# A change to a kernel

A Trainium2 kernel in Tile. Each change is traced through the code before it is run; then its result is given, and at the end why.

## The inputs

The reference program's inputs, by name, type and shape:

~~~text
x: float32 [4, 1024, 256]
ctx_1024: float32 [4, 154, 256]
L0_attn_norm_w: float32 [256]
L0_attn_in_proj_w: float32 [256, 1024]
L0_attn_A_proj_w: float32 [512, 512]
L0_attn_A_proj_b: float32 [512]
L0_attn_A_base: float32 [16]
L0_attn_B_proj_w: float32 [512, 16]
L0_attn_C_proj_w: float32 [512, 16]
L0_attn_D: float32 [512]
L0_attn_out_proj_w: float32 [512, 256]
L0_xattn_Wq: float32 [256, 256]
L0_xattn_bq: float32 [256]
L0_xattn_Wk: float32 [256, 256]
L0_xattn_bk: float32 [256]
L0_xattn_Wv: float32 [256, 256]
L0_xattn_bv: float32 [256]
L0_xattn_Wo: float32 [256, 256]
L0_xattn_bo: float32 [256]
L0_ffn_ln1_g: float32 [256]
L0_ffn_ln1_b: float32 [256]
L0_ffn_ln2_g: float32 [256]
L0_ffn_ln2_b: float32 [256]
L0_ffn_Wq: float32 [256, 256]
L0_ffn_bq: float32 [256]
L0_ffn_Wk: float32 [256, 256]
L0_ffn_bk: float32 [256]
L0_ffn_Wv: float32 [256, 256]
L0_ffn_bv: float32 [256]
L0_ffn_Wo: float32 [256, 256]
L0_ffn_bo: float32 [256]
L0_ffn_Wr: float32 [256, 8]
L0_ffn_br: float32 [8]
L0_ffn_e_w1: float32 [8, 256, 1024]
L0_ffn_e_b1: float32 [8, 1024]
L0_ffn_e_w2: float32 [8, 1024, 256]
L0_ffn_e_b2: float32 [8, 256]
~~~

## The kernel

This version passes the check below. Parts that the changes do not touch are left out, as marked.

~~~python
from contextlib import ExitStack
import concourse.bass as bass
import concourse.tile as tile
from concourse import mybir
from concourse._compat import with_exitstack
from concourse.masks import make_causal_mask, make_identity
F32 = mybir.dt.float32
BF16 = mybir.dt.bfloat16
AF = mybir.ActivationFunctionType
ALU = mybir.AluOpType
AX = mybir.AxisListType
PSUM = bass.MemoryType.PSUM
P = 128
B, T, D = 4, 1024, 256
NT = B * T // P
TB = T // P
DIN, NS = 512, 16
LC, LV = 16, 4
S = 154
SK = S // 2
H, HD = 16, 16
HP = 32
HV = HD + 1
WV = (H - 1) * HV + HP
LEAD = 3
NCH = H * HP // P
E, FF = 8, 1024
EPS_LN, EPS_RMS = 1e-5, 1e-6
MASK = -1e30
BLK = 512
NJ = BLK // P
NC = BLK // LC
NTOK = B * T
XW = 260
TOPK = 2
MB = 256
MJ = MB // P
NB = (TOPK * NTOK + E * (MB - 1)) // MB
NOWHERE = float(1 << 24)
# ... lines 40 to 42 left out
def decoder_layer(ctx: ExitStack, tc: tile.TileContext, out: bass.AP, a: dict):
    nc = tc.nc
    xf = a["x"].rearrange("b (t p) d -> p (b t) d", p=P)
    of = out.rearrange("b (t p) d -> p (b t) d", p=P)
    const = ctx.enter_context(tc.tile_pool(name="const", bufs=1))
    small = ctx.enter_context(tc.tile_pool(name="small", bufs=2))
    xs = const.tile([P, NT, D], F32, name="xs")
    for b in range(B):
        nc.sync.dma_start(out=xs[:, b * TB : (b + 1) * TB, :], in_=xf[:, b * TB : (b + 1) * TB, :])
    ident = const.tile([P, P], F32, name="ident")
# ... lines 53 to 61 left out
    below = const.tile([P, P], BF16, name="below")
    nc.gpsimd.memset(below, 1.0)
    nc.gpsimd.affine_select(
        out=below, in_=below, compare_op=ALU.is_ge, fill=0.0, base=-1, pattern=[[1, P]], channel_multiplier=-1
    )
    ones = const.tile([P, P], BF16, name="ones")
    nc.vector.memset(ones, 1.0)
    tok_i = const.tile([P, NT], I32, name="tok_i")
    nc.gpsimd.iota(tok_i, pattern=[[P, NT]], base=0, channel_multiplier=1)
    tok = const.tile([P, NT], F32, name="tok")
    nc.vector.tensor_copy(tok, tok_i)
    first_i = const.tile([P, E], I32, name="first_i")
    nc.gpsimd.iota(first_i, pattern=[[NTOK, E]], base=0, channel_multiplier=0)
    free = const.tile([P, E], F32, name="free")
    nc.vector.tensor_copy(free, first_i)
    slot0 = const.tile([P, E], F32, name="slot0")
    nc.vector.tensor_copy(slot0, first_i)
    dram = ctx.enter_context(tc.tile_pool(name="dram", bufs=1, space=bass.MemoryType.DRAM))
    routed = dram.tile([E * NTOK, XW], F32, name="routed")
# ... lines 81 to 90 stand in the diff
            nc.gpsimd.dma_start(out=rv[:, r0 : r0 + rows, :], in_=zero.to_broadcast([P, rows, XW]))
    with tc.tile_pool(name="fill", bufs=1) as fp:
        eb1 = fp.tile([P, E, FF // P], F32, name="eb1")
        with nc.allow_non_contiguous_dma(reason="biases once"):
            nc.sync.dma_start(out=eb1, in_=a["L0_ffn_e_b1"].rearrange("e (f p) -> p e f", p=P))
            nc.sync.dma_start(out=b1s.rearrange("e p f -> p e f"), in_=eb1)
    def rstd(out_, var, eps):
        nc.vector.tensor_scalar(out_, var, eps, None, ALU.add)
        return nc.gpsimd.tensor_tensor(out_, out_, minus_half[:, : out_.shape[1]], ALU.pow)
    def stats(src, n, tag):
        mv = small.tile([P, n, 2], F32, tag=f"mv_{tag}", name=f"mv_{tag}")
        for j in range(n):
            st = small.tile([P, 6], F32, tag="bnst", name="bnst", bufs=4)
# ... lines 104 to 106 left out
    def norm(dst, src, n, tag):
        mv = stats(src, n, tag)
        r = small.tile([P, n], F32, tag=f"r_{tag}", name=f"r_{tag}")
        rstd(r, mv[:, :, 1], EPS_LN)
        for j in range(n):
            nc.vector.tensor_scalar(
                dst[:, j, :], src[:, j, :], mv[:, j, 0:1], r[:, j : j + 1], ALU.subtract, ALU.mult
            )
    def merge(*lists):
        at = [((i + 0.5) / len(x), k, i) for k, x in enumerate(lists) for i in range(len(x))]
        for _, k, i in sorted(at):
            lists[k][i]()
    def bits(t):
        return t.rearrange("p c (a b k f) -> p c a b k f", a=2, b=2, f=4)
    def halves(t, h):
        if h == 1:
            v = t.rearrange("p c (g f) -> p (c g) f", f=2)
            return [(v[:, :, x : x + 1], v[:, :, x : x + 1]) for x in range(2)]
        if h == 2:
            v = t.rearrange("p c (g e f) -> p (c g) e f", e=2, f=2)
            return [(v[:, :, x, :], v[:, :, x, 1:2]) for x in range(2)]
        v = t.rearrange("p c (a b k f) -> p (c a) b k f", a=2, b=2, f=4)
# ... lines 129 to 134 stand in the diff
        ps_t = ss.enter_context(tc.tile_pool(name="s_pst", bufs=2, space=PSUM))
        ps_z = ss.enter_context(tc.tile_pool(name="s_psz", bufs=1, space=PSUM))
        def wload(name, shape, src):
            t = wp.tile(shape, F32, name=name)
            nc.scalar.dma_start(out=t, in_=src)
# ... lines 140 to 144 left out
        w_bc = wp.tile([P, 4, 2 * NS], F32, name="w_bc")
# ... lines 146 to 148 left out
        w_o = wload("w_o", [P, 4, D], a["L0_attn_out_proj_w"].rearrange("(k p) n -> p k n", p=P))
        powers = []
        for i in range(2):
            pw = wp.tile([P, LC + 1], F32, name=f"pw{i}")
            col = wp.tile([P, 1], F32, name=f"abase{i}")
# ... lines 154 to 163 left out
        for _ in range(4):
# ... lines 165 to 184 left out
        back = wp.tile([P, 8, LC], F32, name="back")
        for x in range(LC):
            nc.vector.tensor_scalar(back[:, :, x], mine, powers[1][:, LC - 1 - x : LC - x], None, ALU.mult)
        ps = ps_t.tile([P, BLK], F32, tag="tp", name="ps_until")
# ... lines 189 to 202 left out
        same = wp.tile([P, P // 4, 4], F32, name="same")
        nc.vector.tensor_copy(same, fours.unsqueeze(2).to_broadcast([P, P // 4, 4]))
        same = same.rearrange("p g f -> p (g f)")
# ... lines 206 to 208 left out
        carry = wp.tile([P, 4, NS], F32, name="carry")
        def prepare(blk):
            xb = xs[:, blk * NJ : (blk + 1) * NJ, :]
            u = pp.tile([P, NJ, D], F32, tag="u", name="u", bufs=1)
# ... lines 213 to 217 left out
            def normed():
                norm(u, xb, NJ, "s1")
                nc.vector.tensor_add(xb, xb, u)
                mv = stats(u, NJ, "s2")
                ms = small.tile([P, NJ], F32, tag="ms", name="ms")
                nc.vector.tensor_mul(ms, mv[:, :, 0], mv[:, :, 0])
                nc.vector.tensor_add(ms, ms, mv[:, :, 1])
# ... lines 225 to 231 stand in the diff
                tp = ps_p.tile([P, BLK], F32, tag="pp", name="tp")
                for j in range(NJ):
                    nc.tensor.transpose(tp[:, j * P : (j + 1) * P], u[:, j, k * P : (k + 1) * P], ident)
                nc.scalar.mul(
                    xnT[:, k, :].rearrange("p (a k f) -> p k a f", a=4, f=4),
                    tp.rearrange("p (k a f) -> p k a f", a=4, f=4), nw[:, k : k + 1],
                )
# ... lines 239 to 243 left out
            def both():
# ... lines 245 to 247 left out
                nc.scalar.copy(bc[:, 0, :], ps[: 2 * NS, :])
                nc.scalar.copy(
# ... lines 250 to 257 left out
            jobs = [normed] + [lambda k=k: turned(k) for k in range(2)] + [lambda c=c: inner(c) for c in range(8)]
            return (w, sz, p, bc), jobs + [both] + [lambda c=c: gate_of(c) for c in range(4)]
        def scan(blk, w, sz, p, bc):
# ... lines 261 to 267 left out
            jobs = []
            groups = {
# ... lines 270 to 292 left out
            def pairs():
                def mm(ps, at, n, lv, s, t):
# ... lines 295 to 318 left out
                ps = ps_t.tile([P, BLK], F32, tag="tp", name="ps_bt")
# ... lines 320 to 329 left out
            def turn_group(v, name):
                tp = ps_t.tile([P, BLK], F32, tag="tp", name="tp_" + name)
                for c in range(4):
                    nc.tensor.transpose(tp[:, c * P : (c + 1) * P], v(c), ident)
                t = sp.tile([P, BLK], F32, tag="turned", name=name, bufs=8)
# ... lines 335 to 395 left out
            def states(c):
# ... lines 397 to 408 left out
                gt = gates[c % 2]
# ... lines 410 to 423 left out
            def before(c2):
                z = ps_z.tile([P, 2, 4, NC * 4], F32, tag="z", name="z_s")
                for c in range(2):
                    for i in range(NJ):
                        at = slice(i * 32, (i + 1) * 32)
# ... lines 429 to 436 left out
            def gated(c2):
                if c2 == 0:
                    natural.append(sp.tile([P, 4, BLK], F32, tag="nat", name="y_nat"))
# ... lines 440 to 465 left out
        ready, jobs = prepare(0)
        for job in jobs:
            job()
        for blk in range(nblk):
            work = scan(blk, *ready)
            jobs = []
            if blk + 1 < nblk:
                ready, jobs = prepare(blk + 1)
            merge(work, jobs)
    top = ctx.enter_context(tc.tile_pool(name="top", bufs=1))
    gate = top.tile([P, NT, E], F32, name="gate")
    gsel = top.tile([P, NT, TOPK], F32, name="gsel")
    nsel = top.tile([P, NT], F32, name="nsel")
    g2 = top.tile([P, 2], F32, name="ln2_g")
    nc.sync.dma_start(out=g2, in_=a["L0_ffn_ln2_g"].rearrange("(k p) -> p k", p=P))
    b2 = top.tile([P, 2], F32, name="ln2_b")
    nc.sync.dma_start(out=b2, in_=a["L0_ffn_ln2_b"].rearrange("(k p) -> p k", p=P))
    scattered = {}
    def scatter(dma, to):
        for x in scattered.setdefault(to, []):
            tc.declare_no_dep(dma.ins, x, reason="rows of their own")
        scattered[to].append(dma.ins.name)
    with ExitStack() as ss:
        cp = ss.enter_context(tc.tile_pool(name="a_const", bufs=1))
        ap_ = ss.enter_context(tc.tile_pool(name="a_work", bufs=2))
# ... lines 491 to 496 stand in the diff
            return v[:, : H * i].rearrange("p (h i) -> p h i", i=i)[:, :, :HD]
        mpads = [cp.tile([P, NJ, 4, HP], F32, name=f"mpad{i}") for i in range(2)]
        for m in mpads:
            nc.gpsimd.memset(m, 0.0)
        qas = [cp.tile([P, BLK], F32, name=f"qa{i}") for i in range(12)]
        kTs = [cp.tile([P, NCH, T], F32, name=f"kT{i}") for i in range(2)]
        vss = [cp.tile([P, TB, WV], F32, name=f"vs{i}") for i in range(2)]
        def begun(i):
            nc.gpsimd.memset(vss[i], 1.0)
            for c in range(NCH):
                nc.vector.memset(kTs[i][:, c, :], 0.0)
                nc.vector.tensor_scalar(kTs[i][:, c, :], kTs[i][:, c, :], one16, None, ALU.add)
            for q in qas[8 * i : 8 * i + 8]:
                nc.gpsimd.memset(q, 0.0)
        turns = {"m": 0, "v": 0, "k": 0, "q": 0}
        def turn(which, of_):
# ... lines 513 to 519 stand in the diff
            got = []
            def get():
                if not got:
                    got.append(pool(shape, name))
                return got[0]
            return get
        class Weights:
            def __init__(self, name):
                def square(n):
                    w = cp.tile([P, 2, D], F32, tag=n, name=f"{name}_{n}")
                    nc.sync.dma_start(out=w, in_=a[f"{name}_{n}"].rearrange("(k p) n -> p k n", p=P))
                    return w
                def column(n):
                    v = cp.tile([P, 2], F32, tag=n, name=f"{name}_{n}")
                    nc.sync.dma_start(out=v, in_=a[f"{name}_{n}"].rearrange("(k p) -> p k", p=P))
                    return v
                def row(n):
                    w = cp.tile([P, D], F32, tag=n, name=f"{name}_{n}")
                    nc.sync.dma_start(out=w, in_=a[f"{name}_{n}"].partition_broadcast(P))
                    return w
                self.q, self.k, self.v, self.o = square("Wq"), square("Wk"), square("Wv"), square("Wo")
                self.bq, self.bk, self.bv, self.bo = column("bq"), column("bk"), row("bv"), row("bo")
        def transposed(dst, src, n, k, scale=None, bias=None):
            ps = mm_tile("tp")
# ... lines 544 to 550 stand in the diff
                )
        def project(dst, w, b, xT, c2):
            n = xT.shape[2]
            ps = mm_tile("proj")
            for k in range(2):
                nc.tensor.matmul(ps[:, :n], w[:, k, c2 * P : (c2 + 1) * P], xT[:, k, :], start=k == 0, stop=k == 1)
            t = ap_.tile([P, BLK], F32, tag="close", name="close", bufs=2)
            nc.scalar.activation(t[:, :n], ps[:, :n], AF.Identity, bias=b[:, c2 : c2 + 1])
            for h in range(8):
# ... lines 560 to 573 stand in the diff
            n_all = [sum(x for _, x in keys) if diag is None else (diag + j + 1) * P for j in range(NJ)]
            jobs = []
            twice = small.tile([P, NJ, 4], F32, tag="twice", name="twice") if max(n_all) > BLK else None
            def few(j0, pair):
                n = n_all[j0]
                ps = ps_s.tile([P, 2, BLK], F32, tag="sc", name="ps_max")
                for j in range(j0, j0 + 2):
                    for i in range(2):
                        r = slice((2 * pair + i) * HP, (2 * pair + i + 1) * HP)
                        nc.tensor.matmul(
                            ps[:, i, (j - j0) * n : (j - j0 + 1) * n], qT[r, j * P : (j + 1) * P], kT[r, c, :n],
                            start=True, stop=True,
                        )
                nc.vector.tensor_reduce(
                    m[:, j0 : j0 + 2, 2 * pair : 2 * pair + 2, HD].rearrange("p j i -> p i j"),
                    ps[:, :, : 2 * n].rearrange("p i (j n) -> p i j n", n=n), AX.X, ALU.max, negate=True,
                )
            def many(j, s0, pair):
# ... lines 592 to 599 left out
                if s1 == n:
                    x = ps[:, :, s1 - s0 - P : s1 - s0]
                    nc.vector.tensor_add(x, x, mask_qk.unsqueeze(1).to_broadcast([P, 2, P]))
                to = twice[:, j, 2 * pair : 2 * pair + 2] if s0 else m[:, j, 2 * pair : 2 * pair + 2, HD]
                nc.vector.tensor_reduce(to, ps[:, :, : s1 - s0], AX.X, ALU.max, negate=True)
            def put():
                if twice is not None:
                    nc.vector.tensor_tensor(m[:, :, :, HD], m[:, :, :, HD], twice, ALU.min)
                tp = mm_tile("shift")
                for j in range(NJ):
                    nc.tensor.transpose(tp[:, j * P : (j + 1) * P], m[:, j].rearrange("p g i -> p (g i)"), ident)
                shifted.append(ap_.tile([P, BLK], F32, tag="qs", name="qs", bufs=2))
                nc.vector.tensor_add(shifted[0], qT, tp)
            if diag is None:
                for j0 in range(0, NJ, 2):
                    for pair in (0, 1):
                        jobs.append(lambda j0=j0, pair=pair: few(j0, pair))
            else:
                parts = [(min(n - s0, BLK), j, s0) for j, n in enumerate(n_all) for s0 in range(0, n, BLK)]
                for _, j, s0 in sorted(parts, key=lambda x: (-x[0], x[1])):
# ... lines 620 to 626 stand in the diff
            if kt == 0:
                o.append(ps_o.tile([P, BLK], F32, tag="o", name="ps_o"))
            for g in range(4):
                nc.tensor.matmul(
                    o[0][g * HP : (g + 1) * HP, off:],
                    vs[:n, kt, (4 * c + g) * HV : (4 * c + g) * HV + HP],
# ... lines 633 to 640 stand in the diff
            def logits(kt, pair):
                k0, n = keys[kt]
                off = 0 if diag is None else max(0, kt - diag) * P
                cut = diag is not None and kt >= diag
                if pair == 0:
                    waiting.append((unit, kt, n, off, []))
                ps = ps_s.tile([P, 2, BLK], F32, tag="sc", name="ps_exp")
                for i in range(2):
                    r = slice((2 * pair + i) * HP, (2 * pair + i + 1) * HP)
                    nc.tensor.matmul(ps[:n, i, off:], kT[r, c, k0 : k0 + n], shifted[0][r, off:], start=True, stop=True)
                pt = ap_.tile([P, 2, BLK], F32, tag="pt", name="pt", bufs=5)
                nc.scalar.activation(pt[:n, :, off:], ps[:n, :, off:], AF.Exp, scale=HD**-0.5)
                if cut:
                    x = pt[:n, :, off : off + P]
                    nc.gpsimd.affine_select(
                        out=x, in_=x, compare_op=ALU.is_ge, fill=0.0, base=0,
                        pattern=[[0, 2], [1, P]], channel_multiplier=-1,
                    )
                waiting[-1][4].append(pt)
            return [lambda kt=kt, pair=pair: logits(kt, pair) for kt in used for pair in range(2)]
        def joined(oT, res):
            on = lazy(late, [P, NJ, D], "on")
            def back(j):
                tp = mm_tile("back")
                for c in range(NCH):
                    nc.tensor.transpose(tp[:, c * P : (c + 1) * P], oT[c][:, j * P : (j + 1) * P], ident)
                th = tp.rearrange("p (h i) -> p h i", i=HP)
                rec = small.tile([P, H, 1], F32, tag="rec", name="rec")
                nc.vector.reciprocal(rec, th[:, :, HD : HD + 1])
# ... lines 670 to 681 stand in the diff
            return t
        g1, b1 = (
            wload(n, [P, 2], a[f"L0_ffn_{n}"].rearrange("(k p) -> p k", p=P)) for n in ("ln1_g", "ln1_b")
        )
        wr = wload("Wr", [P, 2, E], a["L0_ffn_Wr"].rearrange("(k p) e -> p k e", p=P))
# ... lines 687 to 738 stand in the diff
                    grp.units.append((
                        largest(qTs[c], kT, c, keys, None, shifted),
                        weighing(shifted, kT, vs, c, keys, None, oT, after if c == NCH - 1 else []),
                    ))
            return grp
        def route(blk, xb, vb):
            tl = slice(blk * NJ, (blk + 1) * NJ)
            us = [lazy(late, [P, NJ, XW], f"row{i}") for i in range(TOPK)]
            hb = lazy(late, [P, 2, BLK], "hb")
            sel = small.tile([P, NJ, E], BF16, tag="sel", name="sel")
            jobs = []
            def rows():
                u = us[0]()
                norm(u[:, :, :D], vb, NJ, "h2")
                nc.sync.dma_start(out=plain.rearrange("(n p) d -> p n d", p=P)[:, tl, :], in_=u[:, :, :D])
                nc.gpsimd.tensor_copy(us[1]()[:, :, :D], u[:, :, :D])
# ... lines 755 to 787 stand in the diff
                nc.tensor.matmul(
                    ps[:, NJ * E : 2 * NJ * E], ones, sel.rearrange("p j e -> p (j e)"), start=True, stop=True
                )
                slot = small.tile([P, NJ, E], F32, tag="slot", name="slot")
                for j in range(NJ):
                    nc.vector.tensor_add(slot[:, j, :], ps[:, j * E : (j + 1) * E], free)
                    nc.vector.tensor_add(free, free, ps[:, (NJ + j) * E : (NJ + j + 1) * E])
                nc.vector.tensor_reduce(nsel[:, tl], sel, AX.X, ALU.add)
                off = small.tile([P, NJ, E], F32, tag="off", name="off")
                nc.vector.tensor_scalar(off, sel, -BIG, BIG, ALU.mult, ALU.add)
                for i in range(TOPK):
                    at = small.tile([P, NJ, E], F32, tag=f"at{i}", name=f"at{i}")
                    nc.vector.tensor_tensor(at, slot, off, (ALU.add, ALU.subtract)[i])
                    place = small.tile([P, NJ], F32, tag=f"place{i}", name=f"place{i}")
                    nc.vector.tensor_reduce(place, at, AX.X, (ALU.min, ALU.max)[i])
                    for j in range(NJ):
                        nc.vector.scalar_tensor_tensor(
                            at[:, j, :], at[:, j, :], place[:, j : j + 1], gate[:, blk * NJ + j, :], ALU.is_equal, ALU.mult
                        )
                    nc.vector.tensor_reduce(gsel[:, tl, i], at, AX.X, ALU.add)
                    place_i = small.tile([P, NJ], I32, tag=f"place_i{i}", name=f"place_i{i}")
                    nc.vector.tensor_copy(place_i, place)
                    for j in range(NJ):
                        scatter(
                            nc.gpsimd.indirect_dma_start(
                                out=routed, out_offset=bass.IndirectOffsetOnAxis(ap=place_i[:, j : j + 1], axis=0),
                                in_=us[i]()[:, j, :], in_offset=None,
                                bounds_check=E * NTOK - 1, oob_is_err=False,
# ... lines 816 to 866 stand in the diff
                    grp.units.append((
                        largest(qTs[half][c], kT, c, keys, half * NJ, shifted),
# ... lines 869 to 878 stand in the diff
        search = [(u, job) for u, ((jobs, _), _) in enumerate(units) for job in jobs]
# ... lines 880 to 921 stand in the diff
            ps = ps_1.tile([P, n], F32, tag="ps1", name="ps1")
            for k in range(2):
                nc.tensor.matmul(ps, w1[:, k, f * P : (f + 1) * P], hT[:, k, :], start=k == 0, stop=k == 1)
            nc.scalar.activation(mid[:, f, :], ps, AF.Gelu, bias=bias[:, f : f + 1])
# ... lines 926 to 929 left out
    with ExitStack() as ss:
        rp = ss.enter_context(tc.tile_pool(name="r_tab", bufs=1))
        most = rp.tile([P, 1], F32, name="most")
        nc.vector.tensor_reduce(most, nsel, AX.X, ALU.max)
# ... lines 934 to 936 left out
        with tc.tile_pool(name="r_ps", bufs=1, space=PSUM) as rps:
# ... lines 938 to 948 left out
        begun = rp.tile([P, E, NTOK // MB], F32, name="begun")
# ... lines 950 to 978 left out
        with tc.If(many == 0) as branch:
            with ExitStack() as sb:
                wp = sb.enter_context(tc.tile_pool(name="e_w", bufs=2))
                mp = sb.enter_context(tc.tile_pool(name="e_mid", bufs=2))
                ps_t = sb.enter_context(tc.tile_pool(name="e_pst", bufs=2, space=PSUM))
# ... lines 984 to 999 left out
                before = None
                sb.enter_context(tc.manual_schedule(engines={mybir.EngineType.SP}))
                for n in range(NB):
# ... lines 1003 to 1010 left out
                    bias = wp.tile([P, FF // P], F32, tag="bias", name="bias")
                    nc.sync.dma_start(out=bias, in_=b1s[bass.ds(e, 1)].rearrange("e p f -> p (e f)"))
                    to = mp.tile([P, MJ], I32, tag="to", name="to")
                    nc.vector.tensor_copy(to, xr[:, :, D])
                    hT = mp.tile([P, 2, MB], F32, tag="hT", name="hT")
                    for k in range(2):
                        ps = ps_t.tile([P, MB], F32, tag="tp", name="tp")
# ... lines 1018 to 1023 left out
                    before = (mid, w2, to)
# ... lines 1025 to 1036 left out
        with branch.Else():
            with ExitStack() as sb:
                wp = sb.enter_context(tc.tile_pool(name="d_w", bufs=1))
                mp = sb.enter_context(tc.tile_pool(name="d_mid", bufs=2))
# ... lines 1041 to 1053 left out
                for e in range(E):
# ... lines 1055 to 1058 left out
                    bias = wp.tile([P, FF // P], F32, tag="bias", name="bias")
# ... lines 1060 to 1070 left out
_OUT = ((B, T, D), "float32")
def kernel(**inputs):
# ... lines 1073 to 1081 left out
    shape, dtype = _OUT
# ... lines 1083 to 1087 left out
~~~

## The check

Each version is built for the chip and then run in the instruction-level simulator with its race detector on. The run must end, and the outputs must be finite and agree with the reference within bounds. A version can fail by a data race, a semaphore race, a deadlock, NaN or inf, wrong values, a read of memory that it has not written, or a refusal by the build. The simulator fills memory that was never written with NaN and refuses most reads of bytes that still belong to an earlier tile. Tile gives a tile its slot at its first write; tiles of one tag take their slots in the order in which the code first writes them, while other ready work may be reordered; a deadlock over slots is found when the kernel is built.

## Change 1, to the kernel above

~~~diff
--- before.py
+++ after.py
@@ -81,10 +81,7 @@
     plain = dram.tile([NTOK, D], F32, name="plain")
     parts = dram.tile([TOPK * NTOK, D], F32, name="parts")
     b1s = dram.tile([E, P, FF // P], F32, name="b1s")
-    zero = const.tile([P, 1, XW], F32, name="zero")
-    nc.gpsimd.memset(zero, 0.0)
-    nc.gpsimd.memset(zero[:, :, D : D + 1], NOWHERE)
-    def fill():
+    def fill(zero):
         rows = 16
         rv = routed.rearrange("(p r) w -> p r w", p=P)
         for r0 in range(0, E * NTOK // P, rows):
@@ -129,6 +126,9 @@
         return [(v[:, :, x], v[:, :, x, :, 3:4]) for x in range(2)]
     with ExitStack() as ss:
         wp = ss.enter_context(tc.tile_pool(name="s_w", bufs=1))
+        zero = wp.tile([P, 1, XW], F32, name="zero")
+        nc.gpsimd.memset(zero, 0.0)
+        nc.gpsimd.memset(zero[:, :, D : D + 1], NOWHERE)
         pp = ss.enter_context(tc.tile_pool(name="s_prep", bufs=2))
         sp = ss.enter_context(tc.tile_pool(name="s_scan", bufs=1))
         ps_p = ss.enter_context(tc.tile_pool(name="s_psp", bufs=4, space=PSUM))
@@ -225,7 +225,7 @@
                 after = rstd(ms, ms, EPS_RMS)
                 if blk == 0:
                     with tc.issue_after(after.ins):
-                        fill()
+                        fill(zero)
                 for j in range(NJ):
                     nc.scalar.mul(u[:, j, :], u[:, j, :], ms[:, j : j + 1])
             def turned(k):
@@ -491,6 +491,7 @@
         ps_s = ss.enter_context(tc.tile_pool(name="a_pss", bufs=3, space=PSUM))
         ps_o = ss.enter_context(tc.tile_pool(name="a_pso", bufs=1, space=PSUM))
         ps_m = ss.enter_context(tc.tile_pool(name="a_psm", bufs=1, space=PSUM))
+        ss.enter_context(tc.manual_schedule(engines={mybir.EngineType.PE}))
         def mm_tile(name):
             return ps_m.tile([P, BLK], F32, tag="mm", name=name)
         def heads(v, i):
@@ -513,7 +514,9 @@
             turns[which] += 1
             return of_[(turns[which] - 1) % len(of_)]
         def early(shape, name):
-            return ap_.tile(shape, F32, tag="early", name=name, bufs=2)
+            return ap_.tile(shape, F32, tag="early", name=name, bufs=1)
+        def turned_over(shape, name):
+            return ap_.tile(shape, F32, tag="turned", name=name, bufs=1)
         def late(shape, name):
             return ap_.tile(shape, F32, tag="late", name=name, bufs=3)
         def lazy(pool, shape, name):
@@ -544,7 +547,7 @@
             for j in range(n):
                 nc.tensor.transpose(ps[:, j * P : (j + 1) * P], src[:, j, k * P : (k + 1) * P], ident)
             if scale is None:
-                nc.vector.tensor_copy(dst[:, k, :], ps[:, : n * P])
+                nc.scalar.copy(dst[:, k, :], ps[:, : n * P])
             else:
                 nc.vector.tensor_scalar(
                     dst[:, k, :], ps[:, : n * P], scale[:, k : k + 1], bias[:, k : k + 1], ALU.mult, ALU.add
@@ -560,14 +563,18 @@
                 nc.sync.dma_start(
                     out=dst(2 * c2 + h // 4)[h % 4 * HP : h % 4 * HP + HD, :], in_=t[h * HD : (h + 1) * HD, :n]
                 )
-        def values(dst, w, xT):
-            n = xT.shape[2]
+        def values(dst, w, xT, n):
             ps = mm_tile("vals")
-            for k in range(2):
-                nc.tensor.matmul(ps[:n, :D], xT[:, k, :], w.v[:, k, :], start=k == 0, stop=k == 1)
+            for i in range(2):
+                for k in range(2):
+                    nc.tensor.matmul(
+                        ps[:n, i * D : (i + 1) * D], xT[:, k, i * n : (i + 1) * n], w.v[:, k, :],
+                        start=k == 0, stop=k == 1,
+                    )
             nc.vector.tensor_add(
-                heads(dst, HV), ps[:n, :D].rearrange("p (h i) -> p h i", i=HD),
-                w.bv[:n, :].rearrange("p (h i) -> p h i", i=HD),
+                dst[:n, :, : H * HV].rearrange("p i (h x) -> p i h x", x=HV)[:, :, :, :HD],
+                ps[:n, :].rearrange("p (i h x) -> p i h x", i=2, x=HD),
+                w.bv[:n, :].rearrange("p (h x) -> p h x", x=HD).unsqueeze(1).to_broadcast([n, 2, H, HD]),
             )
         def largest(qT, kT, c, keys, diag, shifted):
             m = turn("m", mpads)
@@ -620,7 +627,7 @@
                     for pair in (0, 1):
                         jobs.append(lambda j=j, s0=s0, pair=pair: many(j, s0, pair))
             return jobs, put
-        waiting, side = [], []
+        waiting, ahead, behind = [], [], []
         def weigh():
             unit, kt, n, off, pts = waiting.pop(0)
             vs, c, last, oT, o, after = unit
@@ -633,8 +640,10 @@
                     pts[g // 2][:n, g % 2, off:], start=kt == 0, stop=kt == last,
                 )
             if kt == last:
-                nc.vector.tensor_copy(oT[c], o[0])
-                side[:0] = after
+                while len(behind) and behind[0].soon and c % NCH == 1:
+                    behind.pop(0).do()
+                nc.scalar.copy(oT[c], o[0])
+                behind.extend(after)
         def weighing(shifted, kT, vs, c, keys, diag, oT, after):
             used = [x for x in range(len(keys)) if diag is None or x < diag + NJ]
             unit = (vs, c, used[-1], oT, [], after)
@@ -670,12 +679,19 @@
                 nc.vector.tensor_mul(
                     on()[:, j, :].rearrange("p (h i) -> p h i", i=HD), th[:, :, :HD], rec.to_broadcast([P, H, HD])
                 )
-            return [lambda j=j: back(j) for j in range(NJ)] + [lambda k=k: transposed(res(), on(), NJ, k) for k in range(2)]
-        def output(w, res, j):
-            ps = mm_tile("wo")
-            for k in range(2):
-                nc.tensor.matmul(ps[:, :D], res[:, k, j * P : (j + 1) * P], w.o[:, k, :], start=k == 0, stop=k == 1)
-            return ps[:, :D]
+            jobs = [Job(lambda j=j: back(j), lag=2 if j == 0 else 1, soon=True) for j in range(NJ)]
+            return jobs + [Job(lambda k=k: transposed(res(), on(), NJ, k), lag=2 - k) for k in range(2)]
+        def outputs(w, res, to):
+            def two(j):
+                ps = mm_tile("wo")
+                for i in range(2):
+                    t = slice((j + i) * P, (j + i + 1) * P)
+                    for k in range(2):
+                        nc.tensor.matmul(
+                            ps[:, i * D : (i + 1) * D], res()[:, k, t], w().o[:, k, :], start=k == 0, stop=k == 1
+                        )
+                nc.vector.tensor_add(to[:, j : j + 2, :], to[:, j : j + 2, :], ps.rearrange("p (i d) -> p i d", i=2))
+            return [Job(lambda j=j: two(j), lag=2 if j == 0 else 1) for j in range(0, NJ, 2)]
         def wload(name, shape, src):
             t = cp.tile(shape, F32, name=name)
             nc.sync.dma_start(out=t, in_=src)
@@ -687,52 +703,63 @@
         br = wload("br", [P, E], a["L0_ffn_br"].partition_broadcast(P))
         eb2 = wload("e_b2", [E, D], a["L0_ffn_e_b2"])
         held = {}
+        routed_blocks = []
+        class Job:
+            def __init__(self, do, lag=1, mm=True, soon=False, block=-1):
+                self.do, self.lag, self.mm, self.soon, self.block = do, lag, mm, soon, block
         class Group:
             def __init__(self):
                 self.before, self.units = [], []
         def context(b):
             grp = Group()
-            cxT = lazy(early, [P, 2, S], "cxT")
+            cxT = lazy(turned_over, [P, 2, S], "cxT")
             kT = turn("k", kTs)
             vs = turn("v", vss)
-            cx = lazy(early, [SK, 2, D], "cx")
-            do = grp.before.append
+            cx = lazy(lambda shape, name: ap_.tile(shape, F32, tag="cx", name=name, bufs=1), [SK, 2, D], "cx")
+            def do(f, **kw):
+                grp.before.append(Job(f, **kw))
             if b == 0:
-                do(lambda: held.update(x=Weights("L0_xattn")))
-                do(lambda: begun(0))
+                do(lambda: held.update(x=Weights("L0_xattn")), mm=False)
+                do(lambda: begun(0), mm=False)
             if b == 1:
-                do(lambda: begun(1))
+                do(lambda: begun(1), mm=False)
             def load():
                 nc.sync.dma_start(out=cx(), in_=a["ctx_1024"][b].rearrange("(c p) d -> p c d", p=SK))
-            def turned(k):
+            def turned():
                 ps = mm_tile("cxT")
-                for i in range(2):
-                    nc.tensor.transpose(ps[:, i * SK : (i + 1) * SK], cx()[:, i, k * P : (k + 1) * P], ident[:SK, :SK])
-                nc.vector.tensor_copy(cxT()[:, k, :], ps[:, :S])
-            do(load)
-            for k in range(2):
-                do(lambda k=k: turned(k))
+                for k in range(2):
+                    for i in range(2):
+                        nc.tensor.transpose(
+                            ps[:, k * S + i * SK : k * S + (i + 1) * SK], cx()[:, i, k * P : (k + 1) * P], ident[:SK, :SK]
+                        )
+                nc.scalar.copy(cxT(), ps[:, : 2 * S].rearrange("p (k s) -> p k s", k=2))
+            def begin(u, xb):
+                norm(u(), xb, NJ, "x")
+                nc.gpsimd.tensor_add(xb, xb, held["x"].bo.unsqueeze(1).to_broadcast([P, NJ, D]))
+            do(load, mm=False)
+            us = [lazy(early, [P, NJ, D], "u") for _ in range(T // BLK)]
+            xbs = [xs[:, (b * (T // BLK) + half) * NJ : (b * (T // BLK) + half + 1) * NJ, :] for half in range(T // BLK)]
+            do(lambda: begin(us[0], xbs[0]), mm=False)
+            do(turned, lag=3 if b else 1)
             for c2 in range(2):
-                do(lambda c2=c2: project(lambda c: kT[:, c, :S], held["x"].k, held["x"].bk, cxT(), c2))
-            for i in range(2):
-                do(lambda i=i: values(vs[:SK, i, :], held["x"], cxT()[:, :, i * SK : (i + 1) * SK]))
+                do(lambda c2=c2: project(lambda c: kT[:, c, :S], held["x"].k, held["x"].bk, cxT(), c2), lag=2 - c2)
+            do(lambda: values(vs[:, :2, :], held["x"], cxT(), SK))
             for half in range(T // BLK):
-                blk = b * (T // BLK) + half
-                xb = xs[:, blk * NJ : (blk + 1) * NJ, :]
-                u = lazy(early, [P, NJ, D], "u")
-                uT = lazy(early, [P, 2, BLK], "uT")
+                xb, u = xbs[half], us[half]
+                uT = lazy(turned_over, [P, 2, BLK], "uT")
                 qTs = [turn("q", qas) for _ in range(NCH)]
                 oT = [ap_.tile([P, BLK], F32, tag="oT", name="oT", bufs=5) for _ in range(NCH)]
                 res = lazy(late, [P, 2, BLK], "res")
-                do(lambda u=u, xb=xb: norm(u(), xb, NJ, "x"))
+                if half:
+                    do(lambda u=u, xb=xb: begin(u, xb), mm=False)
                 for k in range(2):
-                    do(lambda u=u, uT=uT, k=k: transposed(uT(), u(), NJ, k))
+                    do(lambda u=u, uT=uT, k=k: transposed(uT(), u(), NJ, k), lag=3 if half and not k else 1)
                 for c2 in range(2):
-                    do(lambda uT=uT, qTs=qTs, c2=c2: project(lambda c: qTs[c], held["x"].q, held["x"].bq, uT(), c2))
-                do(lambda xb=xb: nc.gpsimd.tensor_add(xb, xb, held["x"].bo.unsqueeze(1).to_broadcast([P, NJ, D])))
-                def add(j, xb=xb, res=res):
-                    nc.vector.tensor_add(xb[:, j, :], xb[:, j, :], output(held["x"], res(), j))
-                after = joined(oT, res) + [lambda j=j, add=add: add(j) for j in range(NJ)]
+                    do(
+                        lambda uT=uT, qTs=qTs, c2=c2: project(lambda c: qTs[c], held["x"].q, held["x"].bq, uT(), c2),
+                        lag=2 - c2,
+                    )
+                after = joined(oT, res) + outputs(lambda: held["x"], res, xb)
                 keys = [(0, SK), (SK, SK)]
                 for c in range(NCH):
                     shifted = []
@@ -755,33 +782,44 @@
                 for i in range(TOPK):
                     nc.gpsimd.memset(us[i]()[:, :, D:], 0.0)
                     nc.gpsimd.tensor_scalar(us[i]()[:, :, D], tok[:, tl], float(i * NTOK), None, ALU.add)
-            def choose(j):
+            lg = small.tile([P, NJ, E], F32, tag="lg", name="lg")
+            gTs = [lazy(lambda shape, name: ap_.tile(shape, F32, tag="gT", name=name, bufs=1), [E, 2 * P], "gT") for _ in range(0, NJ, 2)]
+            def choose():
                 ps = mm_tile("router")
-                for k in range(2):
-                    nc.tensor.matmul(ps[:, :E], hb()[:, k, j * P : (j + 1) * P], wr[:, k, :], start=k == 0, stop=k == 1)
-                lg = small.tile([P, E], F32, tag="lg", name="lg")
-                nc.vector.tensor_add(lg, ps[:, :E], br)
-                best = small.tile([P, E], F32, tag="best", name="best")
-                nc.vector.max(best, lg)
-                low = small.tile([P, 1], F32, tag="low", name="low")
-                nc.vector.tensor_scalar_mul(low, best[:, 0:1], -1.0)
-                ex = small.tile([P, E], F32, tag="ex", name="ex")
-                nc.scalar.activation(ex, lg, AF.Exp, bias=low)
-                kept = small.tile([P, E], F32, tag="kept", name="kept")
-                nc.vector.scalar_tensor_tensor(kept, lg, best[:, 1:2], ex, ALU.is_ge, ALU.mult)
-                nc.vector.tensor_scalar(sel[:, j, :], lg, best[:, 1:2], None, ALU.is_ge)
-                total = small.tile([P, 1], F32, tag="total", name="total")
-                nc.vector.tensor_reduce(total, kept, AX.X, ALU.add)
+                for j in range(NJ):
+                    for k in range(2):
+                        nc.tensor.matmul(
+                            ps[:, j * E : (j + 1) * E], hb()[:, k, j * P : (j + 1) * P], wr[:, k, :],
+                            start=k == 0, stop=k == 1,
+                        )
+                nc.vector.tensor_add(
+                    lg, ps[:, : NJ * E].rearrange("p (j e) -> p j e", j=NJ), br.unsqueeze(1).to_broadcast([P, NJ, E])
+                )
+                best = small.tile([P, NJ, E], F32, tag="best", name="best")
+                for j in range(NJ):
+                    nc.vector.max(best[:, j, :], lg[:, j, :])
+                ex = small.tile([P, NJ, E], F32, tag="ex", name="ex")
+                nc.vector.tensor_sub(ex, lg, best[:, :, 0:1].to_broadcast([P, NJ, E]))
+                nc.scalar.activation(ex, ex, AF.Exp)
+                nc.vector.tensor_tensor(sel, lg, best[:, :, 1:2].to_broadcast([P, NJ, E]), ALU.is_ge)
+                kept = small.tile([P, NJ, E], F32, tag="kept", name="kept")
+                nc.vector.tensor_mul(kept, ex, sel)
+                total = small.tile([P, NJ, 1], F32, tag="total", name="total")
+                nc.vector.tensor_reduce(total[:, :, 0], kept, AX.X, ALU.add)
                 nc.vector.reciprocal(total, total)
-                gt = gate[:, blk * NJ + j, :]
-                nc.vector.tensor_scalar(gt, kept, total, None, ALU.mult)
+                nc.vector.tensor_mul(gate[:, tl, :], kept, total.to_broadcast([P, NJ, E]))
+            def turned(j, gT):
                 tp = mm_tile("gateT")
-                nc.tensor.transpose(tp[:E, :P], gt, ident)
-                gT = small.tile([E, P], F32, tag="gT", name="gT")
-                nc.vector.tensor_copy(gT, tp[:E, :P])
+                for i in range(2):
+                    nc.tensor.transpose(tp[:E, i * P : (i + 1) * P], gate[:, blk * NJ + j + i, :], ident)
+                nc.scalar.copy(gT(), tp[:E, : 2 * P])
+            def biases(j, gT):
                 ps = mm_tile("bias2")
-                nc.tensor.matmul(ps[:, :D], gT, eb2, start=True, stop=True)
-                nc.vector.tensor_add(xb[:, j, :], xb[:, j, :], ps[:, :D])
+                for i in range(2):
+                    nc.tensor.matmul(
+                        ps[:, i * D : (i + 1) * D], gT()[:, i * P : (i + 1) * P], eb2, start=True, stop=True
+                    )
+                nc.vector.tensor_add(xb[:, j : j + 2, :], xb[:, j : j + 2, :], ps.rearrange("p (i d) -> p i d", i=2))
             def places():
                 ps = mm_tile("ranks")
                 nc.tensor.matmul(ps[:, : NJ * E], below, sel.rearrange("p j e -> p (j e)"), start=True, stop=True)
@@ -816,51 +854,65 @@
                             ),
                             "routed",
                         )
-            jobs.append(rows)
+            jobs.append(Job(rows, mm=False))
             for k in range(2):
-                jobs.append(lambda k=k: transposed(hb(), us[0](), NJ, k, g2, b2))
-            for j in range(NJ):
-                jobs.append(lambda j=j: choose(j))
-            jobs.append(places)
+                jobs.append(Job(lambda k=k: transposed(hb(), us[0](), NJ, k, g2, b2), lag=1 if k else 3))
+            jobs.append(Job(choose, lag=2))
+            jobs.append(Job(places, lag=2))
+            for j in range(0, NJ, 2):
+                jobs.append(Job(lambda j=j: turned(j, gTs[j // 2]), lag=1 if j else 2))
+                jobs.append(Job(lambda j=j: biases(j, gTs[j // 2]), lag=2))
             return jobs
         def sequence(b):
             grp = Group()
-            do = grp.before.append
+            def do(f, **kw):
+                grp.before.append(Job(f, **kw))
             if b == 0:
-                do(lambda: held.update(f=Weights("L0_ffn")))
+                do(lambda: held.update(f=Weights("L0_ffn")), mm=False)
             v = [ap_.tile([P, NJ, D], F32, tag="v", name="v", bufs=4) for _ in range(T // BLK)]
             kT = turn("k", kTs)
             vs = turn("v", vss)
             qTs = []
-            for half in range(T // BLK):
+            us = [lazy(early, [P, NJ, D], "u") for _ in range(T // BLK)]
+            def begin(half):
                 blk = b * (T // BLK) + half
                 vb = v[half]
-                u = lazy(early, [P, NJ, D], "u")
-                hT = lazy(early, [P, 2, BLK], "hT")
+                norm(vb, xs[:, blk * NJ : (blk + 1) * NJ, :], NJ, "v")
+                norm(us[half](), vb, NJ, "h")
+                nc.gpsimd.tensor_add(vb, vb, held["f"].bo.unsqueeze(1).to_broadcast([P, NJ, D]))
+            do(lambda: begin(0), mm=False, block=(b - 2) * (T // BLK))
+            for half in range(T // BLK):
+                u = us[half]
+                hT = lazy(turned_over, [P, 2, BLK], "hT")
                 qs = [turn("q", qas) for _ in range(NCH)]
                 qTs.append(qs)
-                do(lambda vb=vb, blk=blk: norm(vb, xs[:, blk * NJ : (blk + 1) * NJ, :], NJ, "v"))
-                do(lambda vb=vb, u=u: norm(u(), vb, NJ, "h"))
                 for k in range(2):
-                    do(lambda u=u, hT=hT, k=k: transposed(hT(), u(), NJ, k, g1, b1))
+                    do(lambda u=u, hT=hT, k=k: transposed(hT(), u(), NJ, k, g1, b1), lag=1 if k or half else 4)
+                if half == 0:
+                    do(lambda: begin(1), mm=False, block=(b - 2) * (T // BLK) + 1)
                 to = slice(half * BLK, (half + 1) * BLK)
                 for c2 in range(2):
+                    do(
+                        lambda to=to, hT=hT, c2=c2: project(lambda c: kT[:, c, to], held["f"].k, held["f"].bk, hT(), c2),
+                        lag=2 - c2,
+                    )
                     do(lambda qs=qs, hT=hT, c2=c2: project(lambda c: qs[c], held["f"].q, held["f"].bq, hT(), c2))
-                    do(lambda to=to, hT=hT, c2=c2: project(lambda c: kT[:, c, to], held["f"].k, held["f"].bk, hT(), c2))
-                for j in range(NJ):
-                    do(lambda half=half, hT=hT, j=j: values(vs[:, half * NJ + j, :], held["f"], hT()[:, :, j * P : (j + 1) * P]))
-                do(lambda vb=vb: nc.gpsimd.tensor_add(vb, vb, held["f"].bo.unsqueeze(1).to_broadcast([P, NJ, D])))
+                for j in range(0, NJ, 2):
+                    do(
+                        lambda half=half, hT=hT, j=j: values(
+                            vs[:, half * NJ + j : half * NJ + j + 2, :], held["f"], hT()[:, :, j * P : (j + 2) * P], P
+                        )
+                    )
             for half in range(T // BLK):
                 blk = b * (T // BLK) + half
                 xb = xs[:, blk * NJ : (blk + 1) * NJ, :]
                 vb = v[half]
                 oT = [ap_.tile([P, BLK], F32, tag="oT", name="oT", bufs=5) for _ in range(NCH)]
                 res = lazy(late, [P, 2, BLK], "res")
-                def add(j, vb=vb, res=res):
-                    nc.vector.tensor_add(vb[:, j, :], vb[:, j, :], output(held["f"], res(), j))
-                after = joined(oT, res) + [lambda j=j, add=add: add(j) for j in range(NJ)]
-                after.append(lambda xb=xb, vb=vb: nc.gpsimd.tensor_add(xb, xb, vb))
+                after = joined(oT, res) + outputs(lambda: held["f"], res, vb)
+                after.append(Job(lambda xb=xb, vb=vb: nc.gpsimd.tensor_add(xb, xb, vb), mm=False))
                 after += route(blk, xb, vb)
+                after.append(Job(lambda: routed_blocks.append(blk), mm=False))
                 keys = [(x * P, P) for x in range(TB)]
                 for c in range(NCH):
                     shifted = []
@@ -869,10 +921,6 @@
                         weighing(shifted, kT, vs, c, keys, half * NJ, oT, after if c == NCH - 1 else []),
                     ))
             return grp
-        def merge(*lists):
-            at = [((i + 0.5) / len(x), k, i) for k, x in enumerate(lists) for i in range(len(x))]
-            for _, k, i in sorted(at):
-                lists[k][i]()
         groups = [context(b) for b in range(B)] + [sequence(b) for b in range(B)]
         units = [u for g in groups for u in g.units]
         firsts = [sum(len(g.units) for g in groups[:k]) for k in range(len(groups))]
@@ -880,42 +928,76 @@
         begins = [0]
         for (jobs, _), _ in units:
             begins.append(begins[-1] + len(jobs))
-        found, put = [0], [0]
+        found, put, now = [0], [0], [0]
+        last = {id(ahead): 0, id(behind): 0}
+        def may(job):
+            return len(routed_blocks) > job.block
+        def take(queue, mm):
+            if queue and now[0] - last[id(queue)] >= queue[0].lag and (mm or not queue[0].mm) and may(queue[0]):
+                job = queue.pop(0)
+                job.do()
+                last[id(queue)] = now[0]
+                return job.mm
+            return None
+        def fill(left):
+            mm = True
+            while True:
+                need = sum(max(1, x.lag) for x in ahead)
+                urgent = need + 2 >= left and not (behind and behind[0].soon)
+                order = (ahead, behind) if urgent else (behind, ahead)
+                done = None
+                for queue in order:
+                    done = take(queue, mm)
+                    if done is not None:
+                        break
+                if done is None:
+                    return
+                mm = mm and not done
         def put_until(u):
+            some = put[0] <= u
             while put[0] <= u:
                 units[put[0]][0][1]()
                 put[0] += 1
+            return some
+        def all_ahead():
+            while ahead:
+                while not may(ahead[0]):
+                    behind.pop(0).do()
+                ahead.pop(0).do()
         def find(upto):
+            some = False
             while found[0] < min(upto, len(search)):
                 u, job = search[found[0]]
                 if u in firsts:
-                    while side:
-                        side.pop(0)()
+                    all_ahead()
                 job()
                 found[0] += 1
-                while put[0] < len(units) and begins[put[0] + 1] + 2 <= found[0]:
-                    put_until(put[0])
-        side += groups[0].before
+                if put[0] < len(units) and begins[put[0] + 1] + 2 <= found[0]:
+                    some = put_until(put[0]) or some
+            return some
+        ahead += groups[0].before
         find(begins[1] + LEAD)
         for u, (_, weigh_jobs) in enumerate(units):
             if u in firsts:
                 g = firsts.index(u) + 1
-                side += groups[g].before if g < len(groups) else []
+                ahead += groups[g].before if g < len(groups) else []
                 limit = (firsts + [len(units) + 1])[g] - 1
             put_until(u)
             n, near, far = len(weigh_jobs), begins[min(u + 1, len(units))], begins[min(u + 2, len(units))]
             for k, job in enumerate(weigh_jobs):
                 job()
-                find(near - (near - far) * (k + 1) // n + LEAD)
+                now[0] += 1
+                some = find(near - (near - far) * (k + 1) // n + LEAD)
+                left = n - k + sum(len(units[x][1]) for x in range(u + 1, limit)) - LEAD
+                if not some:
+                    fill(left)
                 if k % 2 and len(waiting) > 1:
                     weigh()
-                steps = n - k + sum(len(units[x][1]) for x in range(u + 1, limit)) - LEAD
-                for _ in range(-(-len(side) // max(1, steps))):
-                    side.pop(0)()
+                    fill(left)
         while waiting:
             weigh()
-        for job in side:
-            job()
+        for job in behind:
+            job.do()
     def expert_block(w1, w2, bias, hT, n, mp, ps_1):
         mid = mp.tile([P, FF // P, n], F32, tag="mid", name="mid")
         for f in range(FF // P):
~~~

### Trace

1. Hunks in order.
 - `zero` moves from `const` to `s_w`, and `fill` takes it as an argument.
 - `manual_schedule(engines={PE})` is added in the attention stage.
 - Tag "early" goes from 2 slots to 1. New tags are "turned" (1), "cx" (1) and "gT" (1).
 - `transposed` copies on ScalarE.
 - `values` handles two key tiles per PSUM bank.
 - `side` splits into `ahead` and `behind`. `weigh` pops "soon" jobs, and `joined`/`outputs` return `Job`s with lags.
 - `context`, `route` and `sequence` are rebuilt around `Job`, and `choose` is batched.
 - The driver gets `now`, `last`, `may`, `take`, `fill(left)` and `all_ahead`.

2. Does the second `fill` shadow the first? Both live in `decoder_layer`. `normed` calls `fill(zero)` inside the scan stage, before `def fill(left)` executes, so the first binding is used. The two memsets write `zero` before that call. Removing the local `merge` is harmless, since the outer one stays and its only printed caller is the scan.

3. PSUM: `ps_s` is 3 x 2 banks, `ps_o` 1 and `ps_m` 1, which makes 8. `values` writes `ps[:n, i*D:(i+1)*D]`: 2 x 256 fp32 fill one bank. The i=0 group ends before i=1 sends its `start`. The PSUM page says such a start clears bits and leaves data, so the first half stays. `choose` (four groups of 8 columns) and `biases` follow the same order. `tensor_add` in `values` has one PSUM input; the bias is in SBUF. The GpSimd adds touch only SBUF.

4. Slots with "early" at 1: the order is u0 written, u0 transposed twice, then `begin` of u1, in both group kinds. "turned" runs cxT, both projects, `values`, then uT(0), its q projects, then uT(1). Each reader precedes the next first write in PE order. No cycle follows.

5. Could "oT" (5 slots) block PE? The copy at c=0 of the next half takes the fifth slot. At c=1, `while len(behind) and behind[0].soon and c % NCH == 1` forces the back jobs before the copy. This needs the older `after` list drained by then. In context halves its lags sum to 11 against 16 steps. For sequences they sum to about 29, against 32 steps of half 0 or 64 of half 1. It drains.

6. "v" has 4 slots. `begin(half)` of sequence 2 has block 0 or 1 and waits for `len(routed_blocks) > job.block`, so the old v is finished first. `lambda: routed_blocks.append(blk)` binds late, but only the length is read.

7. The fixed buffers `qas`, `kTs` and `vss` are different: they are rotated by hand with `turn`, and nothing versions them. Only the emission order of the code protects them. Four contexts take 32 turns, and 32 mod 12 = 8. Sequence 0 half 0 gets qas[8:12], half 1 qas[0:4]; sequence 1 half 0 gets qas[4:8], and its half 1 gets qas[8:12]. So sequence 1's last q projection overwrites sequence 0 half 0. When is it emitted?

8. The context case first. Steps count logits jobs since the group began. Context b+1 jobs go: load 1, begin 2, turned 5, k 7 and 8, values 9, transposes 10 and 11, q 13 and 14, begin 15, transposes 18 and 19, q 21 and 22. That last pair overwrites half 0 of context b, whose four units of 4 steps end at step 16. Every `put` of theirs is past. The vs write at 9 follows the last old `weigh`, at step 2. Safe. Sequence 0, emitted during context 3, writes its half 1 q no earlier than about step 19, also past 16.

9. Now sequence 1, emitted during sequence 0. It has no Weights job, and blocks -2 and -1 always pass `may`. Lags give: begin(0) 1; transposed (lag 4) 5, then 6; begin(1) 7; k 9, q 10, k 11, q 12; values 13, 14; half 1 transposed 15, 16; k (lag 2) 18, q 19, k 20, q with c2=1 at 21. Does `behind` delay this? Context 3's last list arrives at step 2: back 2, 3, 4, 5, transposed 7 and 8, outputs 10 and 11. It is empty by step 15. Until then two `fill(left)` calls per step let each queue emit one matmul job; a step with `some` set has one call, which falls on 7 (begin(1), `mm=False`, still allowed) and 15 (`behind` empty). `urgent` changes only the order of the queues; it never holds `ahead` back. So the emission at step 21 stands.

10. When does sequence 0 unit c=3 last read qas[11]? For diag 0, `n_all` is 128, 256, 384, 512: 4 parts x 2 pairs = 8 search jobs, and each unit has 4 x 2 = 8 logits. During the weighing of c=2 (steps 17 to 24) `find(near - (near - far) * (k + 1) // n + LEAD)` reaches near + (k+1) + 3. All 8 searches of c=3 are out at k+1=5, step 21, ahead of that step's fill. Its `put` needs `begins[put[0] + 1] + 2 <= found[0]`: (k+1)+3 >= 10, so k+1=7, step 23.

11. At step 21 `project` with c2=1 emits DMAs into `dst(2 * c2 + h // 4)`, that is qs[2] and qs[3], hence qas[10] and qas[11]. qas[10] was finished by its `put` at step 15. qas[11] is not: at step 23 `nc.vector.tensor_add(shifted[0], qT, tp)` reads it. Tile orders that read after the DMA, because the code writes it after, so there is no race, just the wrong operand. Heads 12 to 15 of batch 0, tokens 0 to 511, are weighed with queries of batch 1, tokens 512 to 1023, shifted by the maxima of the old queries.

12. Is this hidden for later sequences? For sequence 2, `begin(1)` waits for block 1 to be routed, late in sequence 1 half 0, and it stands before the projections, so its half 1 q comes far later. Only sequence 1 runs free.

13. Does it show? Four of sixteen heads for 512 tokens get another batch's queries. The rows written are 0 to 15 of each 32, so the shift row stays, and normalised inputs make the exponents moderate. The result is finite; the routing of those tokens may move too.

14. Space in pool `a_work`: "early" gives back 4 KiB; "turned" 4 KiB, "cx" 2 KiB and "gT" 1 KiB come in. The total cannot be formed from the printed lines.

15. Weighing: no build fault, cycle or unwritten read was found. The overwrite of qas[11] is fixed by emission order and holds on every schedule. The forecast is finite but wrong output.

Verdict before the run: it gives wrong values (chance of passing: 14 in 100).

### Result

The version passed the check.

## Why change 1 passed

A near version deadlocked:

~~~text
DeadlockException: Deadlock detected!
Tile v_4082 (needed by I-9650, InstTensorScalarPtr from kernel.py::109) is waiting for a slot of tag 'v' (without tag= or offset=, a tile's tag is its name) of pool 'a_work' (bufs=4); all of that tag's slots are held by v_4046, v_4063, v_4064, v_4081.
If the tiles on a line above must be live at the same time, raise bufs= for their tag or give some of them another tag.
  line 1161, in kernel: with tile.TileContext(nc) as tc:
~~~

From that version to this one (the hunks that bear on the fault; one other is left out):

~~~diff
--- before.py
+++ after.py
@@ -704,7 +704,8 @@
         eb2 = wload("e_b2", [E, D], a["L0_ffn_e_b2"])
         held = {}
+        routed_blocks = []
         class Job:
-            def __init__(self, do, lag=1, mm=True, soon=False):
-                self.do, self.lag, self.mm, self.soon = do, lag, mm, soon
+            def __init__(self, do, lag=1, mm=True, soon=False, block=-1):
+                self.do, self.lag, self.mm, self.soon, self.block = do, lag, mm, soon, block
         class Group:
             def __init__(self):
@@ -880,5 +881,5 @@
                 norm(us[half](), vb, NJ, "h")
                 nc.gpsimd.tensor_add(vb, vb, held["f"].bo.unsqueeze(1).to_broadcast([P, NJ, D]))
-            do(lambda: begin(0), mm=False)
+            do(lambda: begin(0), mm=False, block=(b - 2) * (T // BLK))
             for half in range(T // BLK):
                 u = us[half]
@@ -889,5 +890,5 @@
                     do(lambda u=u, hT=hT, k=k: transposed(hT(), u(), NJ, k, g1, b1), lag=1 if k or half else 4)
                 if half == 0:
-                    do(lambda: begin(1), mm=False)
+                    do(lambda: begin(1), mm=False, block=(b - 2) * (T // BLK) + 1)
                 to = slice(half * BLK, (half + 1) * BLK)
                 for c2 in range(2):
@@ -912,4 +913,5 @@
                 after.append(Job(lambda xb=xb, vb=vb: nc.gpsimd.tensor_add(xb, xb, vb), mm=False))
                 after += route(blk, xb, vb)
+                after.append(Job(lambda: routed_blocks.append(blk), mm=False))
                 keys = [(x * P, P) for x in range(TB)]
                 for c in range(NCH):
@@ -929,8 +931,9 @@
         found, put, now = [0], [0], [0]
         last = {id(ahead): 0, id(behind): 0}
+        def may(job):
+            return len(routed_blocks) > job.block
         def take(queue, mm):
-            if queue and now[0] - last[id(queue)] >= queue[0].lag and (mm or not queue[0].mm):
+            if queue and now[0] - last[id(queue)] >= queue[0].lag and (mm or not queue[0].mm) and may(queue[0]):
                 job = queue.pop(0)
-                print('LOG', now[0], 'ahead' if queue is ahead else 'behind', len(ahead), len(behind), job.do.__code__.co_firstlineno, nc.next_id() if hasattr(nc,'next_id') else '')
                 job.do()
                 last[id(queue)] = now[0]
@@ -959,5 +962,7 @@
         def all_ahead():
             while ahead:
-                print('LOG flush ahead',now[0],len(ahead)); ahead.pop(0).do()
+                while not may(ahead[0]):
+                    behind.pop(0).do()
+                ahead.pop(0).do()
         def find(upto):
             some = False
~~~

The place most easily broken is tag "v": `bufs=4`, two tiles per sequence. Sequence 2 may first write its tiles only where sequence 0's can be released. `begin(0)` and `begin(1)` carry `block=(b - 2) * (T // BLK)` and that plus 1. `take` and `all_ahead` hold them until `len(routed_blocks) > job.block`, and the counting job stands after `route(blk, xb, vb)`, past v's last reader. `all_ahead` runs `behind` jobs until the guard opens.

The near version lacks this. Its message has v_4082 waiting while v_4046, v_4063, v_4064 and v_4081 hold the slots. By the numbering, likely sequence 2's second half waits on sequence 0's second half. That half's closing jobs enter `behind` only at step 2 of sequence 1's weighing and need lags of 13 up to `rows`, v's last reader, so an unguarded `begin(1)` comes sooner. Both norms take "bnst" tiles in `stats`, and tiles of one tag are first written in code order. So likely those of `rows`, which reads the old v, stand behind those of `norm(us[half](), vb, NJ, "h")`, which need the new v.

The deciding rule is in the message: a fifth live tile of a four-slot tag waits for a release.

The hand-rotated `qas` hold too: sequence 1's last q projection is emitted at step 26, after the `put` of c=3 at step 23.

On a chip. No chip run of this version is shown, and a pass in the simulator leaves that open.

The trace in hindsight. Step 9 is false, and steps 11, 13 and 15 fall with it. It assumed "two `fill(left)` calls per step" and that a step with `some` still has one at 7 and 15. The second call stands under `if k % 2 and len(waiting) > 1:`, so odd steps have one call and steps 7, 15 and 23 none. One call emits at most one matmul job, and `behind` goes first unless urgent, so `urgent` does matter.

Recounted for sequence 1: begin(0) 1; transposes 6, 8; begin(1) 9; k 12, q 13, k 14, q 16; values 17, 18; transposes 19, 20; k 22, q 24, k 25, q 26. Step 10's 21 and 23 for c=3 are right, so the old qas[11] is read first.

Step 8 leaned on the same schedule; its times are too early, but later writes only help its conclusion. Step 6 had found the v guard correctly.

To carry over. When jobs from several queues share fixed buffers rotated by hand, read the indentation of every dispatch call and count which steps dispatch nothing before claiming that a write overtakes a read. For a slotted tag, find the guard that keeps a new first write behind the old tile's last reader.
